# A change to a kernel

A Trainium2 kernel in raw Bass. Each change is traced through the code before it is run; then its result is given, and at the end why.

## The inputs

From the reference program:

~~~python
kernel_name = 'mk_xattn_ffn_d1_seqx_r4_51f25f'
~~~

The reference program's inputs, by name, type and shape:

~~~text
x: float32 [4, 512, 512]
itok_BxS_13_99985: int32 [4, 512]
ctx_2048: float32 [4, 512, 512]
L0_ffn_router_w: float32 [8, 512]
L0_ffn_wg: float32 [8, 512, 512]
L0_ffn_wu: float32 [8, 512, 512]
L0_ffn_wd: float32 [8, 512, 512]
~~~

## The kernel

This version passes the check below. Parts that the changes do not touch are left out, as marked.

~~~python
from contextlib import ExitStack
import concourse.bass as bass
from concourse import mybir
ALU = mybir.AluOpType
ACT = mybir.ActivationFunctionType
X = mybir.AxisListType.X
F32 = mybir.dt.float32
F32R = mybir.dt.float32r
BF16 = mybir.dt.bfloat16
F16 = mybir.dt.float16
I8 = mybir.dt.int8
I16 = mybir.dt.int16
I32 = mybir.dt.int32
U32 = mybir.dt.uint32
P = 128
N = 2048
D = 512
K = D // P
TILES = N // P
E1, E2 = 4, 8
B1 = TILES + E1 - 1
B2 = TILES + E2 - 1
MATS = 3 * E2
# ... lines 24 to 28 left out
SCRATCH_ROWS = FILLER_BLOCK + P
# ... lines 30 to 33 left out
EARLY, EARLY_AFTER = 5, 14
# ... lines 35 to 40 stand in the diff
GROUPS = [range(0, 3), range(3, EARLY), range(EARLY, FULL), range(9, 11), range(11, 15), range(15, 19), range(19, B2)]
EXTRA = (21, 22)
ORDER = [m for m in range(MATS) if m not in EXTRA]
ABOVE = 2
# ... lines 45 to 52 left out
EXTRA_TOTAL = {FIRST_PIECE[i] + SUM_PIECES: i for i in range(2)}
# ... lines 54 to 60 stand in the diff
            return stack[-1].enter_context(nc.sbuf_tensor(name, shape, dt))
# ... lines 62 to 68 stand in the diff
        x = [tile[:, :] for tile in x]
        hT_hi = sb("hT_hi", [P, D], F32R)
        p = sb("p", [P, D], F32)
# ... lines 72 to 78 stand in the diff
        before = sb("before", [P, P], F32)
# ... lines 80 to 95 left out
        earlier = sb("earlier", [P, E1 * TILES], F32)
        placed = sb("placed", [P, E1 * TILES], F32)
        place = sb("place", [P, TILES], F32)
# ... lines 99 to 107 left out
        router = sb("router", [P, K * E2], F32)
# ... lines 109 to 114 left out
        w_scale = sb("w_scale", [P, MATS], F32)
        stats = sb("stats", [P, 6], F32)
        moments = [sb(f"moments{i}", [P, 2], F32) for i in range(2)]
        var_eps = [sb(f"var_eps{i}", [P, 1], F32) for i in range(2)]
# ... lines 119 to 124 stand in the diff
        index_f = [sb(f"index_f{i}", [P, 1], F32) for i in range(2)]
        store_at = [sb(f"store_at{i}", [P, 1], I32) for i in range(ROWS)]
# ... lines 127 to 154 left out
        with ExitStack() as inner:
# ... lines 156 to 163 stand in the diff
        relu, relu2 = sb("relu", [P, D], F32), sb("relu2", [P, D], F32)
# ... lines 165 to 168 left out
        def spare(matrix, n, dt):
            first = matrix * K * D
            return ternary[:, first:first + n].bitcast(dt)
        row_hot = spare(12, TILES * P, F16).rearrange("p (t r) -> p t r", t=TILES)
        block_hot = spare(13, TILES * B1, F16).rearrange("p (t b) -> p t b", t=TILES)
# ... lines 174 to 179 stand in the diff
        def staged_of(i):
            return staged_early[i - 2] if i in (2, 3) else staged[i % 2][:, :]
        assert EXTRA[1] == MATS - 2
        extra = ctx_raw[E1 - 1]
        def cols_of(slots, col, n=1):
            if slots[0] < EARLY:
                tile, first = staged[slots[0] // 3], slots[0] % 3
            else:
                tile, first = late_rows, slots[0] - EARLY
            if len(slots) == 1:
                return tile[:, first * ROW + col:first * ROW + col + n]
# ... lines 191 to 197 stand in the diff
        rT_ps, d_ps = bank[7][:, 0:D // 4].bitcast(BF16), [bank[5], bank[6]]
        last_ps = [rT_ps[:, 0:P], tT_ps[:, 0:P]]
        router_ps = bank[4][:, 0:E2]
# ... lines 201 to 211 left out
        ctx_hi_ready, ctx_lo_ready = sem("ctx_hi_ready"), sem("ctx_lo_ready")
        router_sum_ready, router_mean_ready, centred = (
# ... lines 214 to 216 left out
        blocks_hot_ready, pool_hi_ready = sem("blocks_hot_ready"), sem("pool_hi_ready")
# ... lines 218 to 223 left out
        dve_part, act_part, cut_ready = sem("dve_part"), sem("act_part"), sem("cut_ready")
# ... lines 225 to 227 left out
        x_in_sem = [sem(f"x_in{i}") for i in range(RING)]
        stats_ready, moments_ready, var_ready, rstd1_ready = (
            sem(n) for n in ("stats_ready", "moments_ready", "var_ready", "rstd1_ready"))
        h_ready, hT_ready, hT_hi_ready, hT_lo_ready = (sem(n) for n in ("h_ready", "hT_ready", "hT_hi_ready", "hT_lo_ready"))
        a_ready, sil_ready, p_ready = (sem(n) for n in ("a_ready", "sil_ready", "p_ready"))
        pT_ready, pT_hi_ready, pT_lo_ready = (sem(n) for n in ("pT_ready", "pT_hi_ready", "pT_lo_ready"))
# ... lines 234 to 239 stand in the diff
        row_out = [sem(f"row_out{i}") for i in range(ROWS)]
        filler_out, masked_ready, late_token_ready = (sem(n) for n in ("filler_out", "masked_ready", "late_token_ready"))
        slots_ready, experts2_ready, blocks_ready = (sem(n) for n in ("slots_ready", "experts2_ready", "blocks_ready"))
        spread_ready, by_slot_ready = sem("spread_ready"), sem("by_slot_ready")
        x1_in = [sem(f"x1_in{s}") for s in range(B2)]
        first_sizes, sizes = sem("first_sizes"), sem("sizes")
# ... lines 246 to 256 left out
        def sizes_of(group):
            early = group_of(EARLY) - 1
# ... lines 259 to 263 left out
        def _(sp):
            sp.dma_start(token_ids[:, :], tokens_in).then_inc(token_in, 16)
            sp.dma_start(router[:, :], router_in).then_inc(router_landed, 16)
            def load_context(e):
                sp.dma_start(ctx_raw[e], ctx_in[e]).then_inc(ctx_in_sem[e], 16)
            def load_weights(i):
                if i in (2, 3):
                    sp.dma_start(staged_of(i), weights_in[ORDER[i]]).then_inc(staged_early_in[i - 2], 16)
# ... lines 272 to 278 stand in the diff
            load_weights(0)
            load_context(1)
            load_weights(1)
            sp.wait_ge(gathering, 2)
            load_context(2)
# ... lines 284 to 291 stand in the diff
                if i == 12:
                    heads = x1_rows[0:FILLER_BLOCK].rearrange("(e c) w -> c e w", c=CAP)
                    sp.dma_start(heads[0:P], filler[:, None, :].to_broadcast([P, E2, ROW])).then_inc(filler_out, 16)
                if i == FIRST_PIECE[0] + ABOVE + 1:
                    sp.wait_ge(ctx_lo_ready, E1)
# ... lines 297 to 300 left out
            def load(s):
                first = sp.value_load(base[s >= EARLY][s:s + 1, 0:1], min_val=0, max_val=SCRATCH_ROWS - P)
                sp.dma_start(cols_of([s], 0, ROW), x1_rows[bass.ds(first, P)]).then_inc(x1_in[s], 16)
            sp.wait_ge(slots_ready, 1)
            for b in range(EARLY_AFTER - ROWS + 1, EARLY_AFTER + 1):
# ... lines 306 to 312 stand in the diff
            for b in range(B1 - ROWS, B1):
                sp.wait_ge(row_out[b % ROWS], landed(b))
            sp.wait_ge(y_ready, B1)
            sp.wait_ge(filler_out, 32)
# ... lines 317 to 319 left out
        def _(pool):
# ... lines 321 to 357 left out
            def gather(b):
# ... lines 359 to 362 left out
                if b >= RING:
                    pool.wait_ge(x1_ready, b - RING + 1)
                pool.indirect_dma_start(x[b % RING], None, x_in,
                                        bass.IndirectOffsetOnAxis(ap=gather1[:, b:b + 1], axis=0),
                                        bounds_check=last_token, oob_is_err=False).then_inc(x_in_sem[b % RING], 16)
# ... lines 368 to 374 stand in the diff
                if b >= 2:
                    pool.wait_ge(p_ready, b - 1)
# ... lines 377 to 424 left out
            def place(b):
                if not 0 <= b < B1:
                    return
                if b >= ROWS:
                    pool.wait_ge(row_out[b % ROWS], landed(b - ROWS))
                pool.wait_ge(index_ready, b + 1)
                pool.tensor_scalar(store_at[b % ROWS][:, :], index_f[b % 2][:, :], pad1[:, b:b + 1], None, ALU.add)\
                    .then_inc(store_at_ready, 1)
            def store(b):
                if not 0 <= b < B1:
                    return
                pool.wait_ge(store_at_ready, b + 1)
                pool.wait_ge(norm2, norm2_at(b + 1))
                pool.indirect_dma_start(x1_rows, bass.IndirectOffsetOnAxis(ap=store_at[b % ROWS][:, :], axis=0),
                                        row[b % ROWS][:, :], None, bounds_check=last_place, oob_is_err=False)\
                    .then_inc(row_out[b % ROWS], 16)
# ... lines 441 to 454 left out
            pool.wait_ge(tables1_ready, 1)
# ... lines 456 to 465 stand in the diff
                slots = list(GROUPS[group])
                few = slice(slots[0], slots[-1] + 1)
                late = slots[0] >= EARLY
                first, n = (EARLY, B2 - EARLY) if late else (0, EARLY)
# ... lines 470 to 505 left out
            def scatter(b):
# ... lines 507 to 512 left out
                pool.indirect_dma_start(out, bass.IndirectOffsetOnAxis(ap=token, axis=0),
                                        cols_of([b], 0, D), None, bounds_check=last_token, oob_is_err=False)\
# ... lines 515 to 530 stand in the diff
# ... lines 531 to 541 left out
        def _(act):
# ... lines 543 to 549 stand in the diff
                    return
# ... lines 551 to 556 stand in the diff
# ... lines 557 to 559 left out
# ... lines 560 to 569 stand in the diff
# ... lines 570 to 575 left out
# ... lines 576 to 581 stand in the diff
                    act.wait_ge(extra_part, SCALE_PIECES * x + j)
                nc.scalar.activation(ternary[:, m * K * D + first:m * K * D + end].bitcast(I16),
                                     extra[:, first:end], ACT.Copy, scale=w_scale[:, m:m + 1])\
# ... lines 585 to 599 left out
            def silu(b):
                if not 0 <= b < B1:
                    return
                act.wait_ge(a_ready, b + 1)
# ... lines 604 to 618 stand in the diff
                act.wait_ge(hT_ready, b + 1)
                if b >= 1:
                    act.wait_ge(a_ready, b)
                nc.scalar.activation(hT_hi[:, :], hT_ps[:, :], ACT.Copy).then_inc(hT_hi_ready, 1)
# ... lines 623 to 691 left out
            for t in range(2, TICKS):
                evict_pT(t - 1)
                if t == 2:
# ... lines 695 to 702 stand in the diff
                    scale_part(t + ABOVE)
                if t in EXTRA_SCALES:
                    scale_piece(*EXTRA_SCALES[t])
                if t != B1 - 1:
                    sum_abs(min(t, B1 - 1) + 1 + ABOVE)
                if t in EXTRA_SUMS:
# ... lines 709 to 715 stand in the diff
# ... lines 716 to 741 left out
        def _(dve):
# ... lines 743 to 791 left out
            for first, end in HOT_TILES:
                wide = [P, end - first, P]
# ... lines 794 to 803 left out
            wide = [P, B1, E1 - 1]
# ... lines 805 to 819 left out
            dve.tensor_scalar(ebase16[:, :], iota[:, 0:E2], float(CAP // P), 1.0, ALU.mult,
                              ALU.add).then_inc(consts_ready, 1)
            router3 = router[:, :].rearrange("p (k e) -> p k e", k=K)
            dve.wait_ge(router_mean_ready, 1)
            link(dve.tensor_scalar(router_sum[:, :], router_ps, 1.0 / D, None, ALU.mult))
# ... lines 825 to 838 stand in the diff
                dve.tensor_scalar(w_mean[:, m:m + 1], mean_ps[:, 64 + 2 * i:65 + 2 * i], 1.0 / (D * D), EPS,
                                  ALU.mult, ALU.max).then_inc(w_mean_ready, 1)
            def scale_of(i):
                m = ORDER[i]
# ... lines 843 to 848 stand in the diff
                                  staged_of(i)[:, 0:DVE_COLS], w_scale[:, m:m + 1], None, ALU.mult)\
                    .then_inc(dve_part, 1)
            def limit(m):
                cols = slice(m * K * D, (m + 1) * K * D)
# ... lines 853 to 859 stand in the diff
                dve.wait_ge(extra_abs_ready, SUM_PIECES * (x + 1))
                dve.tensor_reduce(abs_sum[:, 2 * i + 1:2 * i + 2], extra_sum[:, SUM_PIECES * x:SUM_PIECES * (x + 1)],
                                  X, ALU.add).then_inc(extra_total_ready, 1)
# ... lines 863 to 897 left out
            def hT_rest(b):
# ... lines 899 to 901 left out
                dve.tensor_tensor(hT_lo[:, :], hT_ps[:, :], hT_hi[:, :].bitcast(F32), ALU.subtract)\
                    .then_inc(hT_lo_ready, 1)
            def gate(b):
# ... lines 905 to 911 stand in the diff
                    return
                dve.wait_ge(pT_hi_ready, b + 1)
                if b >= 1:
                    dve.wait_ge(y_ready, b)
                dve.tensor_tensor(pT_lo[:, :], pT_ps[:, :], pT_hi[:, :].bitcast(F32), ALU.subtract)\
                    .then_inc(pT_lo_ready, 1)
            def residual(b):
                if not 0 <= b < B1:
                    return
                dve.wait_ge(y_ready, b + 1)
                if b >= 2:
# ... lines 923 to 929 stand in the diff
                    return
                dve.wait_ge(x1_ready, b + 1)
                dve.tensor_scalar(row[b % ROWS][:, NEG:NEG + 1], ln2[b % 2][:, 0:1], -1.0 / D, None, ALU.mult)\
                    .then_inc(mean2_ready, 1)
            def largest(b):
                if not 0 <= b < B1:
                    return
# ... lines 937 to 952 stand in the diff
                dve.wait_ge(choice_ready, b + 1)
                if b >= 2:
                    dve.wait_ge(counted, b - 1)
                dve.tensor_scalar(onehot[b % 2][:, :], iota[:, 0:E2], best_at[:, 0:1], valid[:, b:b + 1],
                                  ALU.is_equal, ALU.mult).then_inc(onehot_ready, 1)
            def row_index(b):
                if not 0 <= b < B1:
                    return
                dve.wait_ge(ranked, b + 1)
                if b >= 2:
                    dve.wait_ge(store_at_ready, b - 1)
                dve.scalar_tensor_tensor(picked_rank[:, :], counts_ps, 1.0, onehot[b % 2][:, :], ALU.mult,
                                         ALU.mult, accum_out=index_f[b % 2][:, :]).then_inc(index_ready, 1)
# ... lines 966 to 1072 left out
            def quantise(b):
                if not 0 <= b < B2:
                    return
                dve.wait_ge(x1_in[b], 16)
                if b >= 2:
                    dve.wait_ge(tT_ready, b - 1)
                else:
                    dve.wait_ge(hT_ready, B1)
                dve.tensor_scalar(t8[b % 2][:, :], cols_of([b], 0, D), cols_of([b], NEG), cols_of([b], SCALE),
                                  ALU.add, ALU.mult).then_inc(t8_ready, 1)
# ... lines 1083 to 1173 left out
            aggregate(3)
# ... lines 1175 to 1194 stand in the diff
                    low_half(3, 0)
                next(interlude, None)
                largest(t - 2)
# ... lines 1198 to 1204 stand in the diff
                    if t in EXTRA_MEAN:
                        extra_mean(EXTRA_MEAN[t], t + ABOVE)
                    scale_of(t + ABOVE)
                    if t in EXTRA_MEAN:
                        extra_scale(EXTRA_MEAN[t])
# ... lines 1210 to 1216 stand in the diff
                moments_of(t + 2)
                next(interlude, None)
# ... lines 1219 to 1228 left out
                if 2 < t != B1 - 1:
                    cut(t + ABOVE - 1)
# ... lines 1231 to 1259 stand in the diff
            product_scale(0)
            quantise(3)
# ... lines 1262 to 1294 left out
        def _(pe):
# ... lines 1296 to 1304 left out
            def table_part(first, end):
                for t in range(first, end):
                    last = pe.matmul(bank[6][:, 0:B1], row_hot[:, t, :], block_hot[:, t, :],
                                     start=(t == 0), stop=(t == TILES - 1))
                return last
            for i, (first, end) in enumerate(HOT_TILES):
                pe.wait_ge(hot_ready, i + 1)
                last = table_part(first, end)
# ... lines 1313 to 1318 left out
            def transpose1(ps, src):
# ... lines 1320 to 1326 stand in the diff
                        pe.wait_ge(ctx_lo_ready, 1)
                    if n == 1 and b == 1:
                        pe.wait_ge(ctx_lo_ready, e + 1)
                    if n == 2 and b in (0, 1):
                        pe.wait_ge(hT_lo_ready, b + 1)
# ... lines 1332 to 1341 stand in the diff
                    expert_of[b] = pe.value_load(expert1[0:1, b:b + 1], min_val=0, max_val=E1 - 1)
# ... lines 1343 to 1359 left out
            def first_product(b):
                if not 0 <= b < B1:
                    return
                if b < 2:
                    pe.wait_ge(hT_hi_ready, b + 1)
                    pe.wait_ge(ctx_hi_ready, b + 1)
                    pe.wait_ge(centred, 1)
                else:
                    pe.wait_ge(hT_lo_ready, b + 1)
                    pe.wait_ge(p_ready, b - 1)
                if 2 <= b < E1:
# ... lines 1371 to 1377 stand in the diff
                pe.wait_ge(p_ready, b + 1)
# ... lines 1379 to 1381 left out
            def second_product(b):
                if not 0 <= b < B1:
                    return
                ahead = None
                if b < B1 - 1:
                    pe.wait_ge(pT_lo_ready, b + 1)
                if b == B1 - 2:
                    def ahead():
                        transpose_p(B1 - 1)
                if b == B1 - 1:
                    pe.wait_ge(pT_hi_ready, B1)
                    def ahead():
# ... lines 1394 to 1413 stand in the diff
                last.then_inc(logits_ready, 1)
            def rank(b):
                if not 0 <= b < B1:
                    return
                pe.wait_ge(onehot_ready, b + 1)
                if b > EARLY_AFTER:
                    pe.wait_ge(counts_read, 1)
                pe.matmul(counts_ps, before16[:, :], onehot[b % 2][:, :], start=False, stop=True,
                          skip_group_check=True).then_inc(ranked, 1)
            def count_in(b):
                if not 0 <= b < B1:
                    return
                pe.wait_ge(index_ready, b + 1)
                pe.matmul(counts_ps, from16[:, :], onehot[b % 2][:, :], start=False, stop=True,
                          skip_group_check=True).then_inc(counted, 1)
            def transpose2(ps, src):
                for c in range(K // 2):
                    last = pe.transpose(ps[:, c * P:(c + 1) * P],
                                        src[:, 2 * c * P:2 * (c + 1) * P].bitcast(BF16), ident16[:, :])
                return last
            def product2(ps, left, e, kind, ahead=None):
                for k in range(K):
                    if k == K // 2 and ahead is not None:
                        ahead()
                    last = pe.matmul(ps[:, :], side(left[:, :], k),
# ... lines 1439 to 1479 left out
            def up_product(b):
# ... lines 1481 to 1483 left out
                    pe.wait_ge(prod_ready, b - 1)
# ... lines 1485 to 1491 stand in the diff
                    return
# ... lines 1493 to 1506 left out
            def down_product(b):
                if not 0 <= b < B2:
                    return
# ... lines 1510 to 1516 stand in the diff
# ... lines 1517 to 1519 left out
                ahead = None
                if b == B2 - 1:
                    def ahead():
# ... lines 1523 to 1544 left out
            for t in range(2, B1):
                transpose_p(t - 1)
                first_product(t)
# ... lines 1548 to 1581 stand in the diff
# ... lines 1582 to 1612 left out
def kernel(x, itok_BxS_13_99985, ctx_2048, L0_ffn_router_w, L0_ffn_wg, L0_ffn_wu, L0_ffn_wd):
# ... lines 1614 to 1616 left out
    def chunked(w):
        n = w.shape[0]
        w = w.transpose(0, 2, 1).reshape(n, K, P, w.shape[1])
        return np.ascontiguousarray(w.transpose(0, 2, 1, 3).reshape(n, P, -1))
    def paired(w):
# ... lines 1622 to 1632 stand in the diff
    nc = bacc.Bacc("TRN2", target_bir_lowering=False, num_devices=1, dynamic_dma_scratch_size=4096)
    args = [nc.dram_tensor(name, a.shape, mybir.dt.from_np(a.dtype), kind="ExternalInput").ap()
# ... lines 1635 to 1639 left out
~~~

## The check

Each version is built for the chip and then run in the instruction-level simulator with its race detector on. The run must end, and the outputs must be finite and agree with the reference within bounds. A version can fail by a data race, a semaphore race, a deadlock, NaN or inf, wrong values, a read of memory that it has not written, or a refusal by the build. The simulator fills memory that was never written with NaN and refuses most reads of bytes that still belong to an earlier tile.

## Change 1, to the kernel above

~~~diff
--- before.py
+++ after.py
@@ -35,6 +35,11 @@
 FULL = 9
 RUNS = 2 * E2 + 1
 DVE_COLS = 512
+FOLD = 5
+LEFT, RIGHT = E2, E2 + D
+WIDTH = D + 2 * E2
+CR_TICK = FOLD - 1
+SOLO = FOLD + 2 + 2
 RING, ROWS = 5, 3
 WARM_UP = (9, 3)
 TICKS, STEPS = B1 + 1, B2 + 5
@@ -54,7 +59,7 @@
 EXTRA_MEAN = {FIRST_PIECE[i] + SUM_PIECES + 1: i for i in range(2)}
 EXTRA_SCALES = {FIRST_PIECE[i] + SUM_PIECES + 1 + j: (i, j) for i in range(2) for j in range(SCALE_PIECES)}
 EXTRA_CUT = {FIRST_PIECE[i] + SUM_PIECES + 1 + SCALE_PIECES: i for i in range(2)}
-def moe_program(nc, x_in, tokens_in, ctx_in, router_in, weights_in, out):
+def moe_program(nc, x_in, tokens_in, ctx_in, ctx_rows_in, router_in, weights_in, out):
     with ExitStack() as whole:
         stack = [whole]
         def sb(name, shape, dt):
@@ -62,7 +67,8 @@
         def sem(name):
             return whole.enter_context(nc.semaphore(name))
         x1_rows = nc.dram_tensor("x1_rows", [SCRATCH_ROWS, ROW], F32).ap()
-        bank = [whole.enter_context(nc.psum_tensor(f"bank{i}", [P, D], F32)) for i in range(8)]
+        banks = whole.enter_context(nc.psum_tensor("banks", [P, 8 * D], F32))
+        bank = [banks[:, i * D:(i + 1) * D] for i in range(8)]
         ternary = sb("ternary", [P, MATS * K * D], BF16)
         staged = [sb(f"staged{i}", [P, K * D], F32) for i in range(2)]
         x = [sb(f"x{i}", [P, D], F32) for i in range(RING - 1)]
@@ -72,7 +78,6 @@
         pT_hi, pT_lo = sb("pT_hi", [P, D], F32R), sb("pT_lo", [P, D], F32R)
         row = [sb(f"row{i}", [P, ROW], F32) for i in range(ROWS)]
         squares = sb("squares", [P, D], F32)
-        x1T = sb("x1T", [P, D], F32)
         filler = sb("filler", [P, ROW], F32)
         ident = sb("ident", [P, P], F32)
         ident16 = sb("ident16", [P, P], BF16)
@@ -119,6 +124,8 @@
         rstd1 = [sb(f"rstd1_{i}", [P, 1], F32) for i in range(2)]
         ln2 = [sb(f"ln2_{i}", [P, 5], F32) for i in range(2)]
         best = sb("best", [P, 8], F32)
+        own_logits = [sb(f"own_logits{i}", [P, E2], F32) for i in range(2)]
+        summed = sb("summed", [P, E2], F32)
         best_at = sb("best_at", [P, 8], U32)
         onehot = [sb(f"onehot{i}", [P, E2], BF16) for i in range(2)]
         picked_rank = sb("picked_rank", [P, E2], F32)
@@ -156,8 +163,8 @@
             stack.append(inner)
             h = sb("h", [P, D], F32)
             hT_lo = sb("hT_lo", [P, D], F32R)
-            ctx_hi = sb("ctx_hi", [P, E1 * K * D], F32R)
-            ctx_lo = sb("ctx_lo", [P, E1 * K * D], F32R)
+            ctx_hi = sb("ctx_hi", [P, E1 * K * WIDTH], F32R)
+            ctx_lo = sb("ctx_lo", [P, E1 * K * WIDTH], F32R)
             stack.pop()
         t8 = [sb(f"t8_{i}", [P, D], I8) for i in range(2)]
         qT = [sb(f"qT{i}", [P, D], BF16) for i in range(2)]
@@ -174,6 +181,14 @@
         ones_wide = spare(14, 2 * E1 * TILES, F32)
         ctx_raw = [spare(16 + 2 * e, 2 * K * D, F32) for e in range(E1)]
         assert ORDER[-1] % 3 == 2
+        ctx_rows = [spare(m, 2 * K * D, F32) for m in (12, 14, 16, 20)]
+        early_home = spare(18, 2 * K * D // 2, F32)
+        x1T, router_pad = early_home[:, 0:D], early_home[:, D:D + P]
+        crT = early_home[:, D + P:D + 3 * P]
+        def whole_chunks(halves, e):
+            return halves[:, :].rearrange("p (e k w) -> p e k w", e=E1, k=K)[:, e, :, LEFT:RIGHT]
+        def beside(halves, first):
+            return halves[:, :].rearrange("p (e k w) -> p e k w", e=E1, k=K)[:, :, :, first:first + E2]
         staged_early = [spare(8, 2 * K * D, F32), spare(10, 2 * K * D, F32)]
         x.append(spare(X_MATRIX, 2 * D, F32))
         assert ORDER[X_MATRIX] == X_MATRIX and (B1 - 1) % RING < RING - 1 and X_USERS[-1] + 2 < X_MATRIX - ABOVE
@@ -191,7 +206,14 @@
             three = tile[:, first * ROW:(first + len(slots)) * ROW].rearrange("p (s c) -> p s c", c=ROW)
             return three[:, :, col:col + n]
         hT_ps, pT_ps, x1T_ps, y_ps = bank[0], bank[1], bank[2], bank[3]
-        a_ps = [bank[4], bank[5]]
+        cr_ps = bank[7][:, P:3 * P]
+        own_ps, carried_ps = bank[4][:, D // 2 - E2:D // 2], bank[3][:, D // 2:D // 2 + E2]
+        def a_ps(b):
+            return bank[4 + b % 2] if b < FOLD else banks[:, 4 * D + D // 2:5 * D + D // 2]
+        def y_of(b):
+            return y_ps if b < FOLD else banks[:, 2 * D + D // 2:3 * D + D // 2]
+        def chosen(t):
+            return [b for b in (t - 3,) if b < FOLD] + [b for b in (t - 2,) if b >= FOLD]
         counts_ps, mean_ps, logits_ps = bank[6][:, 0:E2], bank[6], bank[7]
         tT_ps = bank[0][:, 0:D // 4].bitcast(BF16)
         g_ps, u_ps = [bank[4], bank[3]], [bank[1], bank[2]]
@@ -234,6 +256,10 @@
         y_ready, x1_ready, mean2_ready, norm2 = (sem(n) for n in ("y_ready", "x1_ready", "mean2_ready", "norm2"))
         squares_ready, largest_ready = sem("squares_ready"), sem("largest_ready")
         x1T_ready, x1T_copied, logits_ready = (sem(n) for n in ("x1T_ready", "x1T_copied", "logits_ready"))
+        ctx_rows_in_sem = [sem(f"ctx_rows_in{e}") for e in range(E1)]
+        pad_ready, cr_ready, cr_copied, crT_ready, cr_halves_ready, sides_ready, summed_ready = (
+            sem(n) for n in ("pad_ready", "cr_ready", "cr_copied", "crT_ready", "cr_halves_ready", "sides_ready",
+                             "summed_ready"))
         best_ready, choice_ready, onehot_ready = sem("best_ready"), sem("choice_ready"), sem("onehot_ready")
         ranked, index_ready, counted, counts_read = (sem(n) for n in ("ranked", "index_ready", "counted", "counts_read"))
         store_at_ready = sem("store_at_ready")
@@ -272,7 +298,7 @@
                     return
                 if i >= 4:
                     last = i - 4 if i < 6 else i - 2
-                    sp.wait_ge(dve_part, last + 1)
+                    sp.wait_ge(dve_part, min(last + 1, SOLO))
                     sp.wait_ge(act_part, last + 1)
                 sp.dma_start(staged_of(i), weights_in[ORDER[i]]).then_inc(staged_in[i % 2], 16)
             load_context(0)
@@ -284,8 +310,17 @@
             load_weights(2)
             load_weights(3)
             load_context(3)
+            def load_rows(e):
+                sp.wait_ge(ctx_lo_ready, (0, 0, 1, E1 - 1)[e]) if e > 1 else None
+                sp.dma_start(ctx_rows[e], ctx_rows_in[e]).then_inc(ctx_rows_in_sem[e], 16)
             for i in range(4, len(ORDER)):
                 load_weights(i)
+                if i == 5:
+                    load_rows(0)
+                    load_rows(1)
+                if i == 6:
+                    load_rows(2)
+                    load_rows(3)
                 if i == 5:
                     sp.wait_ge(made, 12)
                     sp.dma_start(x1_rows[FILLER_BLOCK:SCRATCH_ROWS], filler[:, :]).then_inc(filler_out, 16)
@@ -306,7 +341,6 @@
                 sp.wait_ge(row_out[b % ROWS], landed(b))
             for s in range(EARLY):
                 if s % 3 == 0:
-                    sp.wait_ge(dve_part, len(ORDER) - 1 + s // 3)
                     sp.wait_ge(act_part, len(ORDER) - 1 + s // 3)
                 load(s)
             sp.wait_ge(slots_ready, 2)
@@ -368,7 +402,15 @@
             def high_halves(e):
                 pool.wait_ge(ctx_lo_ready, e)
                 pool.wait_ge(ctx_in_sem[e], 16)
-                pool.tensor_copy(ctx_hi[:, e * K * D:(e + 1) * K * D], ctx_raw[e]).then_inc(pool_hi_ready, 1)
+                pool.tensor_copy(whole_chunks(ctx_hi, e), ctx_raw[e].rearrange("p (k d) -> p k d", k=K))\
+                    .then_inc(pool_hi_ready, 1)
+            def pad_router():
+                three = router_pad.rearrange("p (k e) -> p k e", k=K)
+                pool.wait_ge(ctx_lo_ready, 2)
+                pool.memset(router_pad, 0.0).then_inc(pad_ready, 1)
+                pool.wait_ge(centred, 1)
+                pool.wait_ge(pad_ready, 1)
+                pool.tensor_copy(three[:, :, 0:E2], router[:, :].rearrange("p (k e) -> p k e", k=K)).then_inc(pad_ready, 1)
             def inverse_deviation(b):
                 if not 0 <= b < B1:
                     return
@@ -456,10 +498,15 @@
             for t in range(TICKS):
                 if t >= 2:
                     gather(t + 3)
+                if t == 3:
+                    pad_router()
+                if t == FOLD + 3:
+                    place(FOLD)
+                    store(FOLD)
                 if t < B1:
                     quantising(t - 2)
-                    place(t - 3)
-                    store(t - 3)
+                    place(chosen(t)[0])
+                    store(chosen(t)[0])
                 if t >= 2:
                     inverse_deviation(t + 2)
             def factors_of(group):
@@ -515,16 +562,14 @@
                     .then_inc(out_done, 16)
             deviation_of(B1 - 2)
             roots_of(B1 - 2)
-            place(B1 - 3)
             scale_of(B1 - 2)
             ratio_of(B1 - 2)
-            store(B1 - 3)
+            place(B1 - 2)
+            store(B1 - 2)
             deviation_of(B1 - 1)
-            place(B1 - 2)
+            place(B1 - 1)
             roots_of(B1 - 1)
-            store(B1 - 2)
             scale_of(B1 - 1)
-            place(B1 - 1)
             ratio_of(B1 - 1)
             store(B1 - 1)
             for u in range(STEPS):
@@ -543,7 +588,7 @@
             act.preload_act_table(ACT.Silu)
             def high_halves(e):
                 act.wait_ge(ctx_in_sem[e], 16)
-                nc.scalar.activation(ctx_hi[:, e * K * D:(e + 1) * K * D], ctx_raw[e], ACT.Copy)\
+                nc.scalar.activation(whole_chunks(ctx_hi, e), ctx_raw[e].rearrange("p (k d) -> p k d", k=K), ACT.Copy)\
                     .then_inc(ctx_hi_ready, 1)
             def sum_abs(i):
                 if i >= len(ORDER):
@@ -551,6 +596,10 @@
                 m = ORDER[i]
                 if m == X_MATRIX:
                     act.wait_ge(x1_ready, X_USERS[-1] + 1)
+                if m == 12:
+                    act.wait_ge(crT_ready, E1 // 2)
+                if m == 18:
+                    act.wait_ge(logits_ready, FOLD)
                 if m > EXTRA[1]:
                     act.wait_ge(extra_part, SCALE_PIECES * len(EXTRA))
                 if i in (2, 3):
@@ -560,10 +609,10 @@
                 nc.scalar.activation(ternary[:, m * K * D:(m + 1) * K * D], staged_of(i), ACT.Abs,
                                      accum_out=abs_sum[:, 2 * i:2 * i + 1]).then_inc(abs_ready, 1)
             def scale_part(i):
-                m = ORDER[i]
+                m, first = ORDER[i], DVE_COLS if i < SOLO else 0
                 act.wait_ge(w_scale_ready, i + 1)
-                nc.scalar.activation(ternary[:, m * K * D + DVE_COLS:(m + 1) * K * D].bitcast(I16),
-                                     staged_of(i)[:, DVE_COLS:], ACT.Copy, scale=w_scale[:, m:m + 1])\
+                nc.scalar.activation(ternary[:, m * K * D + first:(m + 1) * K * D].bitcast(I16),
+                                     staged_of(i)[:, first:], ACT.Copy, scale=w_scale[:, m:m + 1])\
                     .then_inc(act_part, 1)
             def sum_piece(x, j):
                 n = K * D // SUM_PIECES
@@ -576,6 +625,8 @@
             def scale_piece(x, j):
                 m, first, end = EXTRA[x], EXTRA_CUTS[j], EXTRA_CUTS[j + 1]
                 act.wait_ge(extra_scale_ready, x + 1)
+                if x == 0 and j == 0:
+                    act.wait_ge(crT_ready, E1 // 2)
                 if j == 0:
                     act.wait_ge(extra_abs_ready, SUM_PIECES * (x + 1))
                 else:
@@ -604,15 +655,21 @@
                 act.wait_ge(rstd1_ready, b + 1)
                 if b >= 1:
                     act.wait_ge(pT_ready, b)
-                nc.scalar.activation(p[:, :], a_ps[b % 2][:, :], ACT.Silu, scale=rstd1[b % 2][:, :])\
-                    .then_inc(sil_ready, 1)
+                nc.scalar.activation(p[:, :], a_ps(b), ACT.Silu, scale=rstd1[b % 2][:, :]).then_inc(sil_ready, 1)
             def evict_x1T(b):
-                if not 0 <= b < B1:
+                if not 0 <= b < FOLD:
                     return
                 act.wait_ge(x1T_ready, b + 1)
                 if b >= 1:
                     act.wait_ge(logits_ready, b)
-                nc.scalar.activation(x1T[:, :], x1T_ps[:, :], ACT.Copy).then_inc(x1T_copied, 1)
+                else:
+                    act.wait_ge(ctx_lo_ready, 2)
+                nc.scalar.activation(x1T, x1T_ps[:, :], ACT.Copy).then_inc(x1T_copied, 1)
+            def copy_cr(pair):
+                act.wait_ge(cr_ready, pair + 1)
+                if pair >= 1:
+                    act.wait_ge(crT_ready, pair)
+                nc.scalar.activation(crT, cr_ps, ACT.Copy).then_inc(cr_copied, 1)
             def evict_hT(b):
                 if not 0 <= b < B1:
                     return
@@ -695,8 +752,12 @@
                     sum_abs(2 + ABOVE)
                 square(t - 2)
                 silu(t)
+                if t == CR_TICK:
+                    copy_cr(0)
                 evict_x1T(t - 2)
                 evict_hT(t + 1)
+                if t == CR_TICK + 1:
+                    copy_cr(1)
                 if t == 2:
                     scale_part(3)
                 if t < B1:
@@ -709,7 +770,6 @@
                     sum_piece(*EXTRA_SUMS[t])
             evict_tT(0)
             square(B1 - 1)
-            evict_x1T(B1 - 1)
             scale_part(B1 + ABOVE)
             evict_tT(1)
             copy_by_slot(0)
@@ -825,14 +885,44 @@
             dve.tensor_tensor(router3, router3, router_sum[:, None, :].to_broadcast([P, K, E2]),
                               ALU.subtract).then_inc(centred, 1)
             def low_half(e, part):
-                first = part * K * D // 2
-                cols = slice(e * K * D + first, e * K * D + first + K * D // 2)
+                two = slice(part * K // 2, (part + 1) * K // 2)
                 if part == 0:
                     dve.wait_ge(*((ctx_hi_ready, e + 1) if e < 2 else (pool_hi_ready, e - 1)))
-                ins = dve.tensor_tensor(ctx_lo[:, cols], ctx_raw[e][:, first:first + K * D // 2],
-                                        ctx_hi[:, cols].bitcast(F32), ALU.subtract)
+                ins = dve.tensor_tensor(whole_chunks(ctx_lo, e)[:, two],
+                                        ctx_raw[e].rearrange("p (k d) -> p k d", k=K)[:, two],
+                                        whole_chunks(ctx_hi, e)[:, two].bitcast(F32), ALU.subtract)
                 if part == 1:
                     ins.then_inc(ctx_lo_ready, 1)
+            def sides_of_router():
+                wide = [P, E1, K, E2]
+                chunks = router[:, :].rearrange("p (k e) -> p k e", k=K)[:, None, :, :].to_broadcast(wide)
+                dve.tensor_copy(beside(ctx_hi, 0), chunks).then_inc(sides_ready, 1)
+                dve.wait_ge(sides_ready, 1)
+                dve.tensor_tensor(beside(ctx_lo, 0), chunks, beside(ctx_hi, 0).bitcast(F32), ALU.subtract)\
+                    .then_inc(sides_ready, 1)
+            def cr_halves(pair):
+                two = slice(2 * pair, 2 * pair + 2)
+                made_of = cr_ps.rearrange("p (e k w) -> p e k w", e=2, k=K)[:, :, :, 0:E2]
+                high, low = (beside(halves, RIGHT)[:, two] for halves in (ctx_hi, ctx_lo))
+                dve.wait_ge(crT_ready, pair + 1)
+                dve.tensor_copy(high, made_of).then_inc(cr_halves_ready, 1)
+                dve.wait_ge(cr_halves_ready, 2 * pair + 1)
+                dve.tensor_tensor(low, made_of, high.bitcast(F32), ALU.subtract).then_inc(cr_halves_ready, 1)
+            def keep_logits(b):
+                if not FOLD <= b < B1:
+                    return
+                dve.wait_ge(a_ready, b + 1)
+                if b >= FOLD + 2:
+                    dve.wait_ge(summed_ready, b - FOLD - 1)
+                dve.tensor_copy(own_logits[b % 2][:, :], own_ps)
+            def sum_logits(b):
+                if not FOLD <= b < B1:
+                    return
+                dve.wait_ge(y_ready, b + 1)
+                dve.wait_ge(p_ready, b + 1)
+                if b > FOLD:
+                    dve.wait_ge(choice_ready, b)
+                dve.tensor_tensor(summed[:, :], carried_ps, own_logits[b % 2][:, :], ALU.add).then_inc(summed_ready, 1)
             def mean_of(i):
                 m = ORDER[i]
                 dve.wait_ge(mean_ready, i + 1)
@@ -843,6 +933,8 @@
                 dve.wait_ge(w_mean_ready, i + 1)
                 dve.reciprocal(w_scale[:, m:m + 1], w_mean[:, m:m + 1]).then_inc(w_scale_ready, 1)
             def scale_part(i):
+                if i >= SOLO:
+                    return
                 m = ORDER[i]
                 dve.wait_ge(w_scale_ready, i + 1)
                 dve.tensor_scalar(ternary[:, m * K * D:m * K * D + DVE_COLS].bitcast(I16),
@@ -853,7 +945,8 @@
                 dve.tensor_scalar(ternary[:, cols], ternary[:, cols].bitcast(I16), 1.0, -1.0, ALU.min, ALU.max)\
                     .then_inc(cut_ready, 1)
             def cut(i):
-                dve.wait_ge(dve_part, i + 1)
+                if i < SOLO:
+                    dve.wait_ge(dve_part, i + 1)
                 dve.wait_ge(act_part, i + 1)
                 limit(ORDER[i])
             def extra_total(x, i):
@@ -905,7 +998,7 @@
                 if not 0 <= b < B1:
                     return
                 dve.wait_ge(sil_ready, b + 1)
-                dve.scalar_tensor_tensor(p[:, :], a_ps[b % 2][:, :], rstd1[b % 2][:, :], p[:, :],
+                dve.scalar_tensor_tensor(p[:, :], a_ps(b), rstd1[b % 2][:, :], p[:, :],
                                          ALU.mult, ALU.mult).then_inc(p_ready, 1)
             def pT_rest(b):
                 if not 0 <= b < B1:
@@ -923,7 +1016,7 @@
                     dve.wait_ge(norm2, norm2_at(b - 1))
                 if b >= ROWS:
                     dve.wait_ge(row_out[b % ROWS], landed(b - ROWS))
-                dve.scalar_tensor_tensor(row[b % ROWS][:, 0:D], y_ps[:, :], 1.0, x[b % RING], ALU.mult,
+                dve.scalar_tensor_tensor(row[b % ROWS][:, 0:D], y_of(b), 1.0, x[b % RING], ALU.mult,
                                          ALU.add, accum_out=ln2[b % 2][:, 0:1]).then_inc(x1_ready, 1)
             def negative_mean(b):
                 if not 0 <= b < B1:
@@ -937,16 +1030,21 @@
                 dve.wait_ge(squares_ready, b + 1)
                 dve.tensor_scalar(squares[:, :], squares[:, :], 0.0, 1e-37, ALU.max, ALU.max,
                                   accum_out=ln2[b % 2][:, 3:4]).then_inc(largest_ready, 1)
+            def logits_of(b):
+                return logits_ps[:, 0:E2] if b < FOLD else summed[:, :]
             def top_logits(b):
                 if not 0 <= b < B1:
                     return
-                dve.wait_ge(logits_ready, b + 1)
-                dve.max(best[:, :], logits_ps[:, 0:E2]).then_inc(best_ready, 1)
+                if b < FOLD:
+                    dve.wait_ge(logits_ready, b + 1)
+                else:
+                    dve.wait_ge(summed_ready, b - FOLD + 1)
+                dve.max(best[:, :], logits_of(b)).then_inc(best_ready, 1)
             def choice(b):
                 if not 0 <= b < B1:
                     return
                 dve.wait_ge(best_ready, b + 1)
-                dve.max_index(best_at[:, :], best[:, :], logits_ps[:, 0:E2]).then_inc(choice_ready, 1)
+                dve.max_index(best_at[:, :], best[:, :], logits_of(b)).then_inc(choice_ready, 1)
             def one_hot(b):
                 if not 0 <= b < B1:
                     return
@@ -1175,20 +1273,31 @@
             variance(3)
             early, factors = early_slots(), mean_products()
             for t in range(2, TICKS):
-                interlude = early if t == EARLY_AFTER + 4 else iter(())
+                interlude = early if t == EARLY_AFTER + 3 else iter(())
+                first, *second = chosen(t)
+                sum_logits(t - 2)
                 residual(t - 2)
-                top_logits(t - 3)
+                if t == FOLD + 3:
+                    row_index(FOLD)
+                top_logits(first)
                 negative_mean(t - 2)
                 next(interlude, None)
-                choice(t - 3)
+                choice(first)
                 next(interlude, None)
-                one_hot(t - 3)
+                one_hot(first)
                 next(interlude, None)
+                for b in second:
+                    top_logits(b)
                 normalise(t + 1)
+                for b in second:
+                    choice(b)
+                    one_hot(b)
                 if t == 3:
                     low_half(3, 1)
                 next(interlude, None)
                 pT_rest(t - 1)
+                if t in (CR_TICK + 1, CR_TICK + 2):
+                    cr_halves(t - CR_TICK - 1)
                 if t == 2:
                     mean_of(3)
                     scale_of(3)
@@ -1198,7 +1307,10 @@
                 next(interlude, None)
                 if t == 2:
                     scale_part(3)
+                if t == 3:
+                    sides_of_router()
                 next(interlude, None)
+                keep_logits(t)
                 gate(t)
                 if t < B1:
                     mean_of(t + ABOVE)
@@ -1210,7 +1322,7 @@
                     scale_part(t + ABOVE)
                 next(interlude, None)
                 if t < B1:
-                    row_index(t - 3)
+                    row_index(first)
                 next(interlude, None)
                 hT_rest(t + 1)
                 next(interlude, None)
@@ -1231,29 +1343,22 @@
                 if t == B1 - 2:
                     cut(t + ABOVE)
             quantise(0)
-            row_index(B1 - 3)
+            row_index(B1 - 2)
+            sum_logits(B1 - 1)
             residual(B1 - 1)
+            top_logits(B1 - 1)
             negative_mean(B1 - 1)
+            choice(B1 - 1)
             quantise(1)
+            one_hot(B1 - 1)
             mean_of(B1 + ABOVE)
             scale_of(B1 + ABOVE)
-            next(factors)
-            top_logits(B1 - 2)
-            next(factors)
-            choice(B1 - 2)
-            next(factors)
-            one_hot(B1 - 2)
             for _ in factors:
                 pass
+            row_index(B1 - 1)
             largest(B1 - 1)
-            row_index(B1 - 2)
-            scale_part(B1 + ABOVE)
-            top_logits(B1 - 1)
-            choice(B1 - 1)
-            one_hot(B1 - 1)
             quantise(2)
             cut(B1 + ABOVE)
-            row_index(B1 - 1)
             product_of(0)
             first_factors()
             largest_product(0)
@@ -1320,7 +1425,7 @@
                 for k in range(K):
                     last = pe.transpose(ps[:, k * P:(k + 1) * P], src[:, k * P:(k + 1) * P], ident[:, :])
                 return last
-            def product1(ps, hi, lo, e, b=None, ahead=None):
+            def product1(pieces, hi, lo, e, b=None, ahead=None):
                 pairs = [(hi, ctx_hi), (hi, ctx_lo), (lo, ctx_hi)]
                 for n, (left, right) in enumerate(pairs):
                     if n == 1 and b == 0:
@@ -1332,10 +1437,39 @@
                     if n == 2 and ahead is not None:
                         ahead()
                     for k in range(K):
-                        last = pe.matmul(ps[:, :], left[:, k * P:(k + 1) * P],
-                                         right[:, bass.ds(e * (K * D) + k * D, D)],
-                                         start=(n == 0 and k == 0), stop=(n == 2 and k == K - 1))
+                        for ps, first, columns in pieces:
+                            last = pe.matmul(ps, left[:, k * P:(k + 1) * P],
+                                             right[:, bass.ds(e * (K * WIDTH) + k * WIDTH + first, columns)],
+                                             start=(n == 0 and k == 0), stop=(n == 2 and k == K - 1))
                 return last
+            def columns_of(b, second):
+                half = D // 2
+                if b < FOLD:
+                    return [(y_ps[:, :] if second else bank[4 + b % 2][:, :], LEFT, D)]
+                if second:
+                    return [(bank[2][:, half:], LEFT, half), (bank[3][:, 0:half + E2], LEFT + half, half + E2)]
+                return [(bank[4][:, half - E2:], 0, half + E2), (bank[5][:, 0:half], LEFT + half, half)]
+            def cr_products(pair):
+                pe.wait_ge(pad_ready, 2)
+                if pair == 0:
+                    pe.wait_ge(choice_ready, CR_TICK - 2)
+                else:
+                    pe.wait_ge(cr_halves_ready, 2 * pair)
+                for i in range(2):
+                    pe.wait_ge(ctx_rows_in_sem[2 * pair + i], 16)
+                    for k in range(K):
+                        for g in range(K):
+                            last = pe.matmul(cr_ps[g * 32:(g + 1) * 32, i * P:(i + 1) * P],
+                                             router_pad[:, k * 32:(k + 1) * 32],
+                                             ctx_rows[2 * pair + i][:, k * D + g * P:k * D + (g + 1) * P],
+                                             start=(k == 0), stop=(k == K - 1))
+                last.then_inc(cr_ready, 1)
+            def cr_transposes(pair):
+                pe.wait_ge(cr_copied, pair + 1)
+                pe.wait_ge(choice_ready, CR_TICK + pair - 1)
+                for i in range(2):
+                    last = pe.transpose(cr_ps[:, i * P:(i + 1) * P], crT[:, i * P:(i + 1) * P], ident[:, :])
+                last.then_inc(crT_ready, 1)
             expert_of = {}
             def load_expert(b):
                 if 0 <= b < B1:
@@ -1371,7 +1505,11 @@
                     pe.wait_ge(ctx_lo_ready, expert_of[b] + 1)
                 if b == E1:
                     pe.wait_ge(ctx_lo_ready, E1)
-                product1(a_ps[b % 2], hT_hi, hT_lo, expert_of[b], b).then_inc(a_ready, 1)
+                if b >= FOLD:
+                    pe.wait_ge(p_ready, b)
+                if b == FOLD:
+                    pe.wait_ge(sides_ready, 2)
+                product1(columns_of(b, False), hT_hi, hT_lo, expert_of[b], b).then_inc(a_ready, 1)
             def transpose_p(b):
                 if not 0 <= b < B1:
                     return
@@ -1394,20 +1532,27 @@
                         pe.wait_ge(pT_lo_ready, B1)
                 if b >= 1:
                     pe.wait_ge(x1_ready, b)
-                product1(y_ps, pT_hi, pT_lo, expert_of[b], ahead=ahead).then_inc(y_ready, 1)
+                if b == FOLD:
+                    pe.wait_ge(x1T_copied, FOLD)
+                    pe.wait_ge(cr_halves_ready, E1)
+                product1(columns_of(b, True), pT_hi, pT_lo, expert_of[b], ahead=ahead).then_inc(y_ready, 1)
             def transpose_x1(b):
-                if not 0 <= b < B1:
+                if not 0 <= b < FOLD:
                     return
                 pe.wait_ge(x1_ready, b + 1)
                 if b >= 1:
                     pe.wait_ge(x1T_copied, b)
                 transpose1(x1T_ps, row[b % ROWS]).then_inc(x1T_ready, 1)
             def logits(b):
-                if not 0 <= b < B1:
+                if not 0 <= b < FOLD:
                     return
                 pe.wait_ge(x1T_copied, b + 1)
                 if b >= 1:
                     pe.wait_ge(choice_ready, b)
+                if b + 2 >= CR_TICK:
+                    pe.wait_ge(cr_copied, min(b + 3 - CR_TICK, E1 // 2))
+                if b + 2 > CR_TICK:
+                    pe.wait_ge(cr_halves_ready, 2 * (b + 2 - CR_TICK))
                 for k in range(K):
                     last = pe.matmul(logits_ps[:, 0:E2], x1T[:, k * P:(k + 1) * P],
                                      router[:, k * E2:(k + 1) * E2], start=(k == 0), stop=(k == K - 1))
@@ -1485,7 +1630,7 @@
                 if b == 0:
                     pe.wait_ge(pT_lo_ready, B1)
                 if b == 1:
-                    pe.wait_ge(x1T_copied, B1)
+                    pe.wait_ge(x1_ready, B1)
                 product2(u_ps[b % 2], qT[b % 2], ffn_expert[b], 1).then_inc(u_ready, 1)
             def transpose_r(b):
                 if not 0 <= b < B2:
@@ -1510,7 +1655,7 @@
                 pe.wait_ge(rT_ready, b + 1)
                 if b == 0:
                     pe.wait_ge(cut_ready, MATS)
-                    pe.wait_ge(p_ready, B1 - 1)
+                    pe.wait_ge(p_ready, B1)
                 elif b == B2 - 2:
                     pe.wait_ge(prod_ready, B2 - 1)
                 elif b == B2 - 1:
@@ -1548,34 +1693,38 @@
                 load_expert(t + 1)
                 if t == 2:
                     sum_mean(3)
-                rank(t - 3)
+                if t == CR_TICK:
+                    cr_products(0)
+                if t in (CR_TICK + 1, CR_TICK + 2):
+                    cr_transposes(t - CR_TICK - 1)
+                if t == FOLD + 3:
+                    count_in(FOLD)
+                rank(chosen(t)[0])
                 transpose_x1(t - 2)
                 transpose_h(t + 1)
                 sum_mean(t + ABOVE)
+                if t == CR_TICK + 1:
+                    cr_products(1)
                 second_product(t - 1)
                 logits(t - 2)
-                count_in(t - 3)
-            transpose_x1(B1 - 2)
+                count_in(chosen(t)[0])
+                if t == FOLD + 2:
+                    rank(FOLD)
             second_product(B1 - 1)
-            rank(B1 - 3)
-            logits(B1 - 2)
-            count_in(B1 - 3)
+            rank(B1 - 2)
+            count_in(B1 - 2)
             transpose_q(0)
             load_ffn_expert(0)
-            transpose_x1(B1 - 1)
             sum_mean(B1 + ABOVE)
+            rank(B1 - 1)
             gate_product(0)
-            logits(B1 - 1)
-            rank(B1 - 2)
             transpose_q(1)
             spread_means(0)
-            count_in(B1 - 2)
             up_product(0)
             load_ffn_expert(1)
-            rank(B1 - 1)
+            count_in(B1 - 1)
             gate_product(1)
             transpose_q(2)
-            count_in(B1 - 1)
             up_product(1)
             load_ffn_expert(2)
             gate_product(2)
@@ -1622,11 +1771,16 @@
         n = w.shape[0]
         w = w.transpose(0, 2, 1).reshape(n, K // 2, P, 2, w.shape[1])
         return np.ascontiguousarray(w.transpose(0, 2, 1, 3, 4).reshape(n, P, -1))
+    def by_rows(w):
+        n = w.shape[0]
+        w = w.reshape(n, K, P, w.shape[2]).transpose(0, 2, 1, 3)
+        return np.ascontiguousarray(w.reshape(n, P, -1))
     wg, wu, wd = (np.asarray(w) for w in (L0_ffn_wg, L0_ffn_wu, L0_ffn_wd))
     arrays = {
         "x_rows": np.ascontiguousarray(np.asarray(x).reshape(N, D)),
         "token_ids_in": np.ascontiguousarray(np.asarray(itok_BxS_13_99985).reshape(TILES, P).T),
         "ctx_chunks": chunked(np.asarray(ctx_2048)),
+        "ctx_rows": by_rows(np.asarray(ctx_2048)),
         "router_chunks": chunked(np.asarray(L0_ffn_router_w)[None])[0],
         "weight_chunks": paired(np.stack([wg, wu, wd], axis=1).reshape(MATS, D, D)),
     }
~~~

### Trace

1. Inventory.
- Constants: FOLD=5, WIDTH=528, CR_TICK=4, SOLO=9. B1=19, TICKS=20.
- PSUM: one tensor `banks`. `a_ps(b)` and `y_of(b)` straddle banks 4/5 and 2/3 from b=5; `cr_ps` is bank 7 columns 128:384.
- SBUF: `ctx_hi`/`ctx_lo` widened; `x1T`, `router_pad`, `crT` move into matrix 18; `ctx_rows` in matrices 12, 14, 16, 20; `own_logits` and `summed` are new.
- SP: row loads, and `dve_part` waits capped at 9. Pool: `pad_router`, and place/store one tick earlier.
- ACT: `copy_cr`, full-width `scale_part` from i=9. DVE: sides, `cr_halves`, `keep_logits`, `sum_logits`, new tail order.
- PE: two-piece products, cr products and transposes, new tail. Host: `by_rows`.

2. Space. `ctx_hi` and `ctx_lo` each grow by 4·4·16·4 = 1024 B. `x1T` frees 2048 B, and the new logits tiles add 96 B. Growth is negligible.

3. Algebra. `ctx_chunks` holds W[j, kP+p] and `ctx_rows` holds W[kP+p, j]. Output row g*32+e of `cr_ps` is the sum over j of R[e,j]·W[j,gP+i], which is the matrix that p must meet. After transposing, column g*32+e with `w` 0:8 matches `made_of`. Does the x part follow from h? `sum_logits` adds h·R, and the router is centred over D, so subtracting a row mean from x changes nothing. The scale `rstd1` is applied only in `silu` and `gate`, so h is unscaled there. The body of `normalise` is left out.

4. Piece geometry. The first product puts 264 columns in bank 4 at 248:512 (8 router, 256 context) and 256 in bank 5 at 0:256. `own_ps` is 248:256 and `a_ps` starts at 256. The second puts 256 in bank 2 and 264 in bank 3; `carried_ps` is bank 3 columns 256:264. No matmul crosses a bank, and each bank has its own start at n=0, k=0.

5. Does a single a-buffer get overwritten? `first_product(6)` has `pe.wait_ge(p_ready, b)`, that is 6, reached by `gate(5)`, and `keep_logits(5)` precedes it on the FIFO DVE. `own_logits[b%2]` at b=7 waits `summed_ready` 1, from `sum_logits(5)`. Closed. For y, `second_product(6)` waits `x1_ready` 6, after `sum_logits(5)` and `residual(5)`. At b=5 bank 2 is free through `x1T_copied` 5.

6. Bank 7, ticks 4 to 6. `cr_products(0)` waits `choice_ready` 2; `logits(2)` waits `cr_copied` 1; `cr_transposes(0)` waits `choice_ready` 3; `cr_products(1)` waits `cr_halves_ready` 2; `logits(3)` waits `cr_copied` 2; `cr_transposes(1)` waits `choice_ready` 4; `logits(4)` waits `cr_halves_ready` 4. Every start in that bank is fenced from pending readers.

7. Deadlock at ticks 4 to 6? `copy_cr(0)` follows `silu(4)`, and `first_product(4)` precedes `cr_products(0)`. `copy_cr(1)` follows `evict_hT(6)`, and `transpose_h(6)` precedes `cr_products(1)`. `second_product(5)` in tick 6 needs `cr_halves(1)`, which needs `cr_transposes(1)`, earlier in that PE tick. No cycle.

8. Schedule switch. chosen(6)=[3], chosen(7)=[4,5], chosen(8)=[6], chosen(19)=[17]. PE tick 7: rank(4), count_in(4), rank(5); tick 8: count_in(5), rank(6). DVE tick 8 runs `row_index(5)` before the rest. `one_hot(5)` waits `counted` 4 and `one_hot(6)` waits 5, both issued by tick 7. Pool tick 8 places and stores 5, then 6. Each block is handled once.

9. Early counts. `row_index(14)` is at tick 16, `early` at tick 17, and `rank(15)` waits `counts_read` at tick 17. `early` follows `residual(15)`, whose product is in PE tick 16. Consistent.

10. Spare matrices. `ctx_raw` sits at 16, 18, 20, 22. Rows 2 wait `ctx_lo_ready` 1 and rows 3 wait 3; `x1T` and `router_pad` wait 2. Rows 0 and 1 cover `row_hot`, `block_hot` and `ones_wide`; the loads follow `load_weights(5)`, with `dve_part` and `act_part` at 2. The preamble position of the reader of `ones_wide` is left out. `X_MATRIX` must exceed 18 by the assert (user 14) and be below 21, so 19 or 20; the line is left out, and 20 would clash with rows 3. Later writers: `m == 12` waits `crT_ready` 2, `m == 18` waits `logits_ready` 5, and `scale_piece` for 21 waits `crT_ready` 2. Where `sum_piece` writes is left out.

11. Staging. For i≥9 ACT reads all columns, so `act_part` alone frees the buffer; the cap at 9 equals the number of DVE parts. `cut` follows the same split.

12. Tail. Removing `transpose_x1(B1-1)` drops a PE wait on `x1_ready` 19 before `gate_product(1)` writes bank 3. `rank(B1-1)` precedes it and needs `one_hot(18)`, issued after `residual(18)`. Closed. `down_product(0)` into bank 5 waits `p_ready` 19. `rank(18)` needs `one_hot(18)`, ahead of the factors; `spread_means(0)` precedes `count_in(18)`. Acyclic in what is printed.

13. Bank sharing on disjoint bytes. `keep_logits(b)` and ACT `silu(b)` both wait only for `a_ready` b+1, and both read bank 4. The Trainium skill's PSUM page says two engines reading one bank and quadrant together collide on hardware. Both are reads of disjoint columns, so no value depends on order in a byte-level detector; whether the simulator models read-against-read is not shown. Likewise `rank(18)` writes bank 6 columns 0:8 while `mean_of(21)` may read columns 106 on, since `one_hot(18)` now precedes `mean_of`. This stays an open risk.

14. Operand legality. `sum_logits` takes one PSUM and one SBUF input. Pool touches no PSUM. The cr outputs start at partitions 0/32/64/96 with M=32. The broadcast copies have three free dims. Legal.

15. Weighing. No printed line gives overlapping bytes without order, a cycle or a wrong number. The riskiest new access is the shared `own_ps` in bank 4, whose overwrite is closed by `pe.wait_ge(p_ready, b)`; the concurrent bank-4 read is the main doubt, then the unseen preamble order for rows 0 and 1. The version is expected to pass, with a bank conflict as the leading alternative.

Verdict before the run: it passes the check (chance of passing: 68 in 100).

### Result

The version failed with a data race.

~~~text
PsumBankConflict: PSUM bank conflict (core 0): DVE READ(banks) and the earlier Activation READ(banks) both use PSUM bank 4, partitions 0-31, and nothing orders them: the earlier instruction is Activation instruction #44 and engine DVE is only synchronized with Activation instructions through #43.
Prior Instruction I-1310 : ACT Activation wait:S[pT_ready]>=5 out=[dt.float32@p_set:[[512, 128], [1, 512]]] in=[dt.float32@banks_set+2304:[[4096, 128], [1, 512]], 0, dt.float32@rstd1_1_set:[[1, 128], [1, 1]], 0] func=ActivationFunctionType.Silu  update:S[sil_ready]++1
Current Instruction I-2222 : DVE TensorCopy wait:S[a_ready]>=6 out=[dt.float32@own_logits1_set:[[8, 128], [1, 8]]] in=[dt.float32@banks_set+2296:[[4096, 128], [1, 8]]] 
~~~

## Trying a fix

Step 13 found this: `silu(5)` (the Activation read) and `keep_logits(5)` (the DVE read) share bank 4 behind `a_ready` 6. DVE needs `sil_ready`. Its other pair, `rank(18)` writing bank 6 beside `mean_of(21)`, needs `rank` before `sum_mean`.

~~~diff
--- before.py
+++ after.py
@@ -912,5 +912,5 @@
                 if not FOLD <= b < B1:
                     return
-                dve.wait_ge(a_ready, b + 1)
+                dve.wait_ge(sil_ready, b + 1)
                 if b >= FOLD + 2:
                     dve.wait_ge(summed_ready, b - FOLD - 1)
@@ -1716,6 +1716,6 @@
             transpose_q(0)
             load_ffn_expert(0)
+            rank(B1 - 1)
             sum_mean(B1 + ABOVE)
-            rank(B1 - 1)
             gate_product(0)
             transpose_q(1)
~~~

`silu(b)` itself waits for the product, and `gate(b)`, next on DVE, already waits for the same `sil_ready` count, so no cycle arises. In the tail `one_hot(18)` precedes `mean_of(21)`, so `rank(18)` can run first and `mean_ready` then orders the read. The printed bank 7 and bank 2/3 uses look ordered. The left-out tail lines, such as the bank of `spread_means`, and numerical agreement remain the risks. Chance of passing: 77 in 100.

The patched version passed the check.

The pass confirms the order on bank 4, and the check found no further fault behind it; the patched version was not run on a chip. It cures the fault. It gives up the overlap of the copy with `silu`, and `sum_mean(21)` now also waits behind `rank(18)`. The swap is not proven alone, and "needs" is too strong: calling `mean_of(21)` before `one_hot(18)` on DVE would order that pair too.

## Why change 1 failed

By the message and the Trainium skill's PSUM page, two engines on one bank and quadrant collide, reads against reads included. Before the change the only other read of the first product was `gate`, which came after `silu` through `sil_ready`. The change added `keep_logits`, whose wait at b=5 was for `a_ready` alone.

A chip could be harmed if the two reads overlap in time: the page measured ScalarE-read with VectorE-read raising `PSUM_COLLISION` (status 1004), mostly with wrong data. This kernel was not run on a chip.

The trace in hindsight. Step 13 found the exact pair and kept it as an open risk, but discounted it with "no value depends on order in a byte-level detector", an assumed checker. The page it cited includes reads against reads, with mostly wrong data, so disjoint columns did not make the pair harmless. Its word "only" was also loose: `silu` waits for `rstd1_ready` and `pT_ready` too, but by the message none of these waits orders it against the copy. Step 15 then looked for "overlapping bytes without order", where the rule goes by bank and quadrant. Step 8's "before the rest" is also wrong: in DVE tick 8 `sum_logits(6)` and `residual(6)` stand ahead of `row_index(5)`. That slip did not cause the failure. Step 5's "Closed" holds for overwriting by PE but left out ACT as a neighbour.

Step 13's second suspicion was also sound as a reading of the code: in the failing tail nothing printed keeps the write of `rank(18)` from the read of `mean_of(21)`. No run reported that pair or tested it alone. In the patched version `rank(18)` comes before `sum_mean(21)` on PE, whose result `mean_of(21)` waits for. The space sums of step 2 and the bank 7 semaphore counts of step 6 recount correctly.

To carry over. When a change adds an access to a PSUM bank that another engine also uses, list every pair of accesses by different engines to that bank and quadrant, reads included. Require each pair to be ordered, by a wait or a chain of waits, even where the columns are disjoint.
